# Uneven split of the expert hidden width in the down projection, with the small remainder packed as high and low halves on one set of partitions

A Trainium2 kernel in raw Bass, reviewed for correctness before it was run.

## The reference

~~~python
import numpy as np
import jax
import jax.numpy as jnp
def _softmax(x, axis=-1):
    return jax.nn.softmax(x, axis=axis)
def _gelu(x):
    return jax.nn.gelu(x, approximate=True)
def _silu(x):
    return jax.nn.silu(x)
def _sigmoid(x):
    return jax.nn.sigmoid(x)
def _layernorm(x, axis=-1, eps=1e-05):
    m = jnp.mean(x, axis=axis, keepdims=True)
    v = jnp.var(x, axis=axis, keepdims=True)
    return (x - m) / jnp.sqrt(v + eps)
def _scatter_add(tgt, idx, src, axis=0):
    return tgt.at[idx].add(src)
def _segment_sum(src, seg, n):
    return jax.ops.segment_sum(src, seg, n)
kernel_name = 'mk_seq_preln_d1_jaxref_r8_9fbb9d'
def setup_inputs(seed: int=0):
    np.random.seed(seed)
    _w = jnp.asarray
    def _L0_attn_setup():
        import jax, jax.numpy as jnp
        import numpy as np
        import math
        EMBED_DIM = 256
        N_HEADS = 16
        HEAD_DIM = EMBED_DIM // N_HEADS
        THETA_BASE = 10000.0
        def _rope_freqs(seq_len):
            i = jnp.arange(HEAD_DIM // 2, dtype=jnp.float32)
            inv_freq = 1.0 / THETA_BASE ** (2.0 * i / HEAD_DIM)
            pos = jnp.arange(seq_len, dtype=jnp.float32)
            th = jnp.outer(pos, inv_freq)
            return (jnp.cos(th), jnp.sin(th))
        def _rope(t, cos, sin):
            b, h, s, d = t.shape
            tr = t.reshape(b, h, s, d // 2, 2)
            x0, x1 = (tr[..., 0], tr[..., 1])
            r0 = x0 * cos - x1 * sin
            r1 = x0 * sin + x1 * cos
            return jnp.stack([r0, r1], axis=-1).reshape(b, h, s, d)
        key = jax.random.key(seed)
        k1, k2, k3 = jax.random.split(key, 3)
        B, S = (2, 256)
        x = jax.random.normal(k1, (B, S, EMBED_DIM), jnp.float32)
        scale = EMBED_DIM ** (-0.5)
        Wqkv = jax.random.normal(k2, (EMBED_DIM, 3 * EMBED_DIM), jnp.float32) * scale
        Wo = jax.random.normal(k3, (EMBED_DIM, EMBED_DIM), jnp.float32) * scale
        return {'x': x, 'Wqkv': Wqkv, 'Wo': Wo}
    _L0_attn_in = _L0_attn_setup()
    def _L0_ffn_setup():
        import jax, jax.numpy as jnp
        import numpy as np
        DIM = 256
        INTER = 176
        E = 16
        TOPK = 4
        G = 4
        TOPK_G = 2
        N_SHARED = 2
        SHARED_INTER = N_SHARED * INTER
        ROUTE_SCALE = 1.0
        def _moe_forward(x, Wg, W1, W3, W2, Ws1, Ws3, Ws2):
            B, S, D = x.shape
            xt = x.reshape(-1, D)
            T = xt.shape[0]
            scores = jax.nn.softmax(xt @ Wg.T, axis=-1)
            sg = scores.reshape(T, G, E // G)
            group_scores = sg.max(axis=-1)
            gidx = jax.lax.top_k(group_scores, TOPK_G)[1]
            gmask = jax.nn.one_hot(gidx, G, dtype=jnp.float32).sum(axis=1) > 0
            masked = jnp.where(gmask[:, :, None], sg, -jnp.inf).reshape(T, E)
            topi = jax.lax.top_k(masked, TOPK)[1]
            weights = jnp.take_along_axis(scores, topi, axis=1) * ROUTE_SCALE
            combine = jnp.zeros((T, E), xt.dtype).at[jnp.arange(T)[:, None], topi].add(weights)
            h = jax.nn.silu(jnp.einsum('td,eid->eti', xt, W1)) * jnp.einsum('td,eid->eti', xt, W3)
            expert_out = jnp.einsum('eti,edi->etd', h, W2)
            y = jnp.einsum('etd,te->td', expert_out, combine)
            z = jax.nn.silu(xt @ Ws1.T) * (xt @ Ws3.T) @ Ws2.T
            return (y + z).reshape(B, S, D)
        key = jax.random.key(seed)
        ks = jax.random.split(key, 8)
        s = 0.02
        x = jax.random.normal(ks[0], (1, 256, DIM), dtype=jnp.float32)
        Wg = jax.random.normal(ks[1], (E, DIM), dtype=jnp.float32) * s
        W1 = jax.random.normal(ks[2], (E, INTER, DIM), dtype=jnp.float32) * s
        W3 = jax.random.normal(ks[3], (E, INTER, DIM), dtype=jnp.float32) * s
        W2 = jax.random.normal(ks[4], (E, DIM, INTER), dtype=jnp.float32) * s
        Ws1 = jax.random.normal(ks[5], (SHARED_INTER, DIM), dtype=jnp.float32) * s
        Ws3 = jax.random.normal(ks[6], (SHARED_INTER, DIM), dtype=jnp.float32) * s
        Ws2 = jax.random.normal(ks[7], (DIM, SHARED_INTER), dtype=jnp.float32) * s
        return {'x': x, 'Wg': Wg, 'W1': W1, 'W3': W3, 'W2': W2, 'Ws1': Ws1, 'Ws3': Ws3, 'Ws2': Ws2}
    _L0_ffn_in = _L0_ffn_setup()
    _d = {'L0_attn_x': _L0_attn_in['x'], 'L0_attn_Wqkv': _L0_attn_in['Wqkv'], 'L0_attn_Wo': _L0_attn_in['Wo'], 'L0_ffn_Wg': _L0_ffn_in['Wg'], 'L0_ffn_W1': _L0_ffn_in['W1'], 'L0_ffn_W3': _L0_ffn_in['W3'], 'L0_ffn_W2': _L0_ffn_in['W2'], 'L0_ffn_Ws1': _L0_ffn_in['Ws1'], 'L0_ffn_Ws3': _L0_ffn_in['Ws3'], 'L0_ffn_Ws2': _L0_ffn_in['Ws2']}
    _x0 = _d['L0_attn_x']
    _d['L0_attn_x'] = jax.random.normal(jax.random.fold_in(jax.random.key(seed), 1), (16, 256, 256), dtype=_x0.dtype)
    del _x0
    return _d
def reference(L0_attn_x, L0_attn_Wqkv, L0_attn_Wo, L0_ffn_Wg, L0_ffn_W1, L0_ffn_W3, L0_ffn_W2, L0_ffn_Ws1, L0_ffn_Ws3, L0_ffn_Ws2):
    def _L0_attn_ref(x, Wqkv, Wo):
        import jax, jax.numpy as jnp
        import numpy as np
        import math
        EMBED_DIM = 256
        N_HEADS = 16
        HEAD_DIM = EMBED_DIM // N_HEADS
        THETA_BASE = 10000.0
        def _rope_freqs(seq_len):
            i = jnp.arange(HEAD_DIM // 2, dtype=jnp.float32)
            inv_freq = 1.0 / THETA_BASE ** (2.0 * i / HEAD_DIM)
            pos = jnp.arange(seq_len, dtype=jnp.float32)
            th = jnp.outer(pos, inv_freq)
            return (jnp.cos(th), jnp.sin(th))
        def _rope(t, cos, sin):
            b, h, s, d = t.shape
            tr = t.reshape(b, h, s, d // 2, 2)
            x0, x1 = (tr[..., 0], tr[..., 1])
            r0 = x0 * cos - x1 * sin
            r1 = x0 * sin + x1 * cos
            return jnp.stack([r0, r1], axis=-1).reshape(b, h, s, d)
        B, S, E = x.shape
        H, D = (N_HEADS, E // N_HEADS)
        qkv = x @ Wqkv
        q, k, v = jnp.split(qkv, 3, axis=-1)
        heads = lambda t: t.reshape(B, S, H, D).transpose(0, 2, 1, 3)
        q, k, v = (heads(q), heads(k), heads(v))
        cos, sin = _rope_freqs(S)
        q = _rope(q, cos, sin)
        k = _rope(k, cos, sin)
        scores = jnp.einsum('bhqd,bhkd->bhqk', q, k) / math.sqrt(D)
        causal = jnp.tril(jnp.ones((S, S), dtype=bool))
        scores = jnp.where(causal, scores, -jnp.inf)
        attn = jax.nn.softmax(scores, axis=-1)
        op = jnp.einsum('bhqk,bhkd->bhqd', attn, v)
        op = op.transpose(0, 2, 1, 3).reshape(B, S, E)
        return op @ Wo
    def _L0_ffn_ref(x, Wg, W1, W3, W2, Ws1, Ws3, Ws2):
        import jax, jax.numpy as jnp
        import numpy as np
        DIM = 256
        INTER = 176
        E = 16
        TOPK = 4
        G = 4
        TOPK_G = 2
        N_SHARED = 2
        SHARED_INTER = N_SHARED * INTER
        ROUTE_SCALE = 1.0
        def _moe_forward(x, Wg, W1, W3, W2, Ws1, Ws3, Ws2):
            B, S, D = x.shape
            xt = x.reshape(-1, D)
            T = xt.shape[0]
            scores = jax.nn.softmax(xt @ Wg.T, axis=-1)
            sg = scores.reshape(T, G, E // G)
            group_scores = sg.max(axis=-1)
            gidx = jax.lax.top_k(group_scores, TOPK_G)[1]
            gmask = jax.nn.one_hot(gidx, G, dtype=jnp.float32).sum(axis=1) > 0
            masked = jnp.where(gmask[:, :, None], sg, -jnp.inf).reshape(T, E)
            topi = jax.lax.top_k(masked, TOPK)[1]
            weights = jnp.take_along_axis(scores, topi, axis=1) * ROUTE_SCALE
            combine = jnp.zeros((T, E), xt.dtype).at[jnp.arange(T)[:, None], topi].add(weights)
            h = jax.nn.silu(jnp.einsum('td,eid->eti', xt, W1)) * jnp.einsum('td,eid->eti', xt, W3)
            expert_out = jnp.einsum('eti,edi->etd', h, W2)
            y = jnp.einsum('etd,te->td', expert_out, combine)
            z = jax.nn.silu(xt @ Ws1.T) * (xt @ Ws3.T) @ Ws2.T
            return (y + z).reshape(B, S, D)
        return _moe_forward(x, Wg, W1, W3, W2, Ws1, Ws3, Ws2)
    x = L0_attn_x
    x = x + _L0_attn_ref(_layernorm(x, axis=-1), L0_attn_Wqkv, L0_attn_Wo)
    x = x + _L0_ffn_ref(_layernorm(x, axis=-1), L0_ffn_Wg, L0_ffn_W1, L0_ffn_W3, L0_ffn_W2, L0_ffn_Ws1, L0_ffn_Ws3, L0_ffn_Ws2)
    return x
_drawn_inputs = setup_inputs
def setup_inputs(seed=0):
    import zlib
    import numpy as np
    out = dict(_drawn_inputs(seed))
    spreads = {}
    factors = {'L0_ffn_Wg': 8.0,
     'L0_ffn_W1': 8.0,
     'L0_ffn_W3': 8.0,
     'L0_ffn_W2': 8.0,
     'L0_ffn_Ws1': 2.945,
     'L0_ffn_Ws3': 2.918,
     'L0_ffn_Ws2': 2.919}
    for name, (base, spread) in spreads.items():
        noise = np.random.default_rng([zlib.crc32(name.encode()), seed]).standard_normal(out[name].shape)
        drawn = base * np.exp(spread * noise) if base else spread * noise
        out[name] = jnp.asarray(drawn.astype(out[name].dtype))
    for name, factor in factors.items():
        out[name] = (out[name] * factor).astype(out[name].dtype)
    return out
~~~

## The kernel before

This version passed the check below.

Parts that the change does not touch are left out, as marked.

~~~python
from contextlib import ExitStack
import concourse.bass as bass
from concourse import mybir
F32 = mybir.dt.float32
F32R = mybir.dt.float32r
BF16 = mybir.dt.bfloat16
I32 = mybir.dt.int32
U32 = mybir.dt.uint32
ALU = mybir.AluOpType
ACT = mybir.ActivationFunctionType
AX = mybir.AxisListType
P = 128
B, S, D = 16, 256, 256
H, HD = 16, 16
PAIRS = HD // 2
TPB = S // P
KT = D // P
T = B * S
NT = T // P
E, TOPK = 16, 4
G, TOPG = 4, 2
I = 176
IC = 88
NC_E = I // IC
SI = 352
NC_S = SI // IC
EPS = 1e-5
VW = 32
HALVES = (slice(0, H // 2), slice(H // 2, H))
SLOT = HD
SLOTS = 3
KB = SLOTS * SLOT
HI_SLOTS, LO_SLOT = ((0, 1), (0, 2)), (2, 1)
ODD, MAXROW = 64, 112
UNITS, PASS = 6, 3
TOKEN = D + E
ROW = D + E + 4
NACC = 3
WE = KT * SI + NC_E * D
NEG = -1e30
CAP = T + P
NBLK = T * TOPK // P + E - 1
NX, NV, NPT, NXN = 5, 3, 2, 4
LOADS = 4
NXB, NYB, NST, NW = 6, 6, 4, 10
NF, TF = 8, 4
PASSES = ((0, 0), (0, 1), (1, 0))
class Waits:
    def __init__(self, eng):
        self.eng, self.reached = eng, {}
    def wait_ge(self, sem, value):
        if value > self.reached.get(id(sem), 0):
            self.eng.wait_ge(sem, value)
            self.reached[id(sem)] = value
STAGES = {
    "attend": ((2.13, 2.82), 19, 20),
    "maxima": ((1.2, 2.08), 19, 19),
    "project": ((0, 0.673), 18, 23),
    "mix": ((2.85, 3.9), 22, 23),
    "shared": ((4.092, 4.97), 16, 17),
    "route": ((5.023, 6.4), 39, 39),
    "load": ((-1, -0.99), 1, 1),
}
TAKES = {
    "project": {7: ["xT"], 10: ["q0"], 12: ["q1"], 15: ["v"]},
    "maxima": {**{k: [f"m{k}"] for k in range(UNITS)}, 7: ["mT0"],
# ... lines 67 to 72 left out
GIVES = {
# ... lines 74 to 113 left out
ON_ATTEND, ON_MIX = 9, 12
EXPERT_STEPS = (5 * ON_ATTEND, 5 * ON_MIX, 5 * ON_MIX + 1)
def layer_kernel(nc, a, out):
    ctx = ExitStack()
    with ctx:
        part1 = ExitStack()
        def sb(name, shape, dt, scope=None):
            return (scope or ctx).enter_context(nc.sbuf_tensor(name, shape, dt))
        def sb1(name, shape, dt):
            return sb(name, shape, dt, part1)
        def sem(name):
            return ctx.enter_context(nc.semaphore(name))
        def sems(name, n):
            return [sem(f"{name}{i}") for i in range(n)]
        qk_scr = nc.dram_tensor("qk_scr", (B, 2, SLOTS, 2, P, S), F32).ap()
        rows_scr = nc.dram_tensor("rows_scr", (E * CAP, ROW), F32).ap()
        acc_scr = [nc.dram_tensor(f"acc_scr{i}", (T + P, D), F32).ap() for i in range(NACC)]
        bank = [ctx.enter_context(nc.psum_tensor(f"bank{i}", [P, 512], F32)) for i in range(8)]
        SCORES, OUT = (5, 6), 7
# ... lines 133 to 154 left out
        off_t = sb("off_t", [P, NBLK], I32)
        def pair(name, shape, scope=part1):
            return [sb(f"{name}_{p}", shape, F32R, scope) for p in ("hi", "lo")]
        wqkv = pair("wqkv", [P, KT, 3 * D])
# ... lines 159 to 195 left out
        rows_of = [sb1(f"rows_of{i}", [P, TPB, TOPK], I32) for i in range(2)]
        lmax = sb1("lmax", [P, TPB], F32)
        lsum = sb1("lsum", [P, TPB], F32)
        score = sb1("score", [P, TPB, E], F32)
        g8 = sb1("g8", [P, TPB, 8], F32)
        gtop = sb1("gtop", [P, TPB, 8], F32)
        gidx = sb1("gidx", [P, TPB, 8], U32)
        gidf = sb1("gidf", [P, TPB, TOPG], F32)
        geq = sb1("geq", [P, TPB, TOPG, G], F32)
        gsel = sb1("gsel", [P, TPB, G], F32)
        masked = sb1("masked", [P, TPB, E], F32)
        etop = sb1("etop", [P, TPB, 8], F32)
        eidx = sb1("eidx", [P, TPB, 8], U32)
        eidf = sb1("eidf", [P, TPB, TOPK], F32)
        onehot = sb1("onehot", [P, TPB, TOPK, E], F32)
        picks = sb1("picks", [P, TPB, E], BF16)
        place = sb1("place", [P, TPB, E], F32)
        placed = sb1("placed", [P, TPB, TOPK, E], F32)
        part1.close()
        part2 = ExitStack()
        def sb2(name, shape, dt):
            return sb(name, shape, dt, part2)
        st = [sb2(f"st{i}", [P, WE], F32) for i in range(NST)]
        wexp = sb2("wexp", [P, E * 2 * WE], F32R)
        xb = [sb2(f"xb{i}", [P, ROW], F32) for i in range(NXB)]
        xbT = [pair(f"xbT{i}", [P, KT, P], part2) for i in range(2)]
        silu = sb2("silu", [P, I], F32)
        up = [sb2(f"up{i}", [P, I], F32) for i in range(2)]
        upT = [pair(f"upT{i}", [IC, NC_E, P], part2) for i in range(2)]
        yb = [sb2(f"yb{i}", [P, D], F32) for i in range(NYB)]
        picked = sb2("picked", [P, E], F32)
        weight = [sb2(f"weight{i}", [P, 1], F32) for i in range(NW)]
        token = [sb2(f"token{i}", [P, 1], I32) for i in range(NW)]
        part2.close()
        part3 = ExitStack()
        acc = [[sb(f"acc{i}_{k}", [P, TF, D], F32, part3) for k in range(NACC)] for i in range(NF)]
        part3.close()
        d_const, d_zero, d_stage, d_tail = (sem(f"d_{x}") for x in ("const", "zero", "stage", "tail"))
        d_scr = sems("d_scr", 2)
        d_w = sems("d_w", NST)
        d_x = sems("d_x", NX)
        d_stack = [sems(f"d_stack{i}_", 2) for i in range(2)]
        d_nmax = [sems(f"d_nmax{i}_", 2) for i in range(2)]
        d_base = sems("d_base", 2)
        d_rows = sems("d_rows", NXN)
        d_xb = sems("d_xb", NXB)
        d_add = sems("d_add", NACC)
        d_acc = sems("d_acc", NF)
        d_out = sems("d_out", NF)
        s_const, s_identb = sem("s_const"), sem("s_identb")
        s_stats, s_aggr, s_veps, s_rstd, s_shift, s_norm = (
            sems(f"s_{x}", 2) for x in ("stats", "aggr", "veps", "rstd", "shift", "norm"))
        (s_xn_turned, s_xT_hi, s_xT, s_qk, s_v, s_rope_ab, s_rope_sub, s_rope_add, s_vhat, s_qk_hi,
         s_qk_lo) = (sem(f"s_{x}") for x in ("xn_turned", "xT_hi", "xT", "qk", "v", "rope_ab", "rope_sub",
                                             "rope_add", "vhat", "qk_hi", "qk_lo"))
        s_raw, s_max, s_max_turned, s_nmax_hi, s_nmax = (
# ... lines 252 to 268 left out
        ROUTE = 22
        PICKED, PLACED = 18, 20
        TAB_OFF, TAB_ROW, TAB_PICKS = 11, 14, 15
        FILLED = 17 + NXN + 2 * NV
        CONSTS = FILLED + 4
# ... lines 274 to 306 left out
        WEIGHTS = (("wqkv", wqkv, P), ("wo", wo, P), ("wsg", wsg, P), ("ws2", ws2, IC))
# ... lines 308 to 314 left out
        def sync_program(e):
# ... lines 316 to 346 left out
            def stack(b, half):
                w.wait_ge(s_const, FILLED + 2 * (b % 2) + 2)
                w.wait_ge(s_scores, 4 * PASS * (b - 2) + 2 * PASS * (half + 1))
                for qk in range(2):
                    w.wait_ge(d_scr[qk], 48 * (b + 1))
                    rows = qk_scr[b, qk].rearrange("s r (p h) t -> (s r p) h t", h=H)
                    for quad in range(2):
                        first = 8 * half + 4 * quad
                        to = (first, 4 * half)[qk]
                        e.dma_start((qst, kst)[qk][b % 2][ODD * quad:ODD * quad + KB, to:to + 4, :].bitcast(F32),
                                    rows[:, first:first + 4, :]).then_inc(d_stack[b % 2][half], 16)
            def maxima(b, k):
                if k not in (9, 18):
# ... lines 360 to 372 left out
            def load_expert(x):
                w.wait_ge(s_wexp, x - NST + 1)
                e.dma_start(st[x % NST][:], a["wexp"][x]).then_inc(d_w[x % NST], 16)
            def load_experts(k):
                if k == 0:
# ... lines 378 to 450 left out
        def tensor_program(e):
# ... lines 452 to 465 left out
            def project(b, k):
# ... lines 467 to 470 left out
                elif k in (10, 12):
# ... lines 472 to 475 left out
                    for two in range(2):
                        col = (2 * qk + two) * P
                        ins = product(ps[:, two * S:(two + 1) * S], lambda s, k: wqkv[s][:, k, col:col + P],
                                      lambda m, k: xT[m][:, k, :], KT)
                    ins.then_inc(s_qk)
                elif k == 15:
                    ps = free_bank(w, "project", b, "v")
                    for i in range(TPB):
                        ins = product(ps[:, i * D:(i + 1) * D], lambda s, k: xT[s][:, k, i * P:(i + 1) * P],
                                      lambda m, k: wqkv[m][:, k, 2 * D:3 * D], KT)
                    ins.then_inc(s_v)
            def raw_scores(b, j):
                half, h, n, i = maxima_unit(j)
# ... lines 489 to 497 left out
                e.matmul(ps[:].rearrange("p (h k) -> p h k", h=n)[:, :, i * P:(i + 1) * P], ident_b[:],
                         mask_b[:, 0:n, :], start=False, stop=True, skip_group_check=True).then_inc(s_raw)
            def maxima(b, k):
                if k in range(UNITS):
# ... lines 502 to 510 left out
            def values(b, g):
# ... lines 512 to 515 left out
                for kt in range(2):
                    for j in range(4):
                        mov = pt[:, 0:3:2, j, :] if kt == 0 else pt[:, 1, j, :]
                        ins = e.matmul(bank[OUT][32 * j:32 * j + VW, kt * P:S], vhat[b % NV][:, kt, 4 * g + j, :], mov,
                                       start=(kt == 0), stop=(kt == 1), skip_group_check=True)
                ins.then_inc(s_pv)
            def attend(b, k):
                g, r = divmod(k, 4)
                q, k_ = qst[b % 2], kst[b % 2]
                if k < 16 and r < PASS:
# ... lines 526 to 531 left out
                    for j in range(heads):
                        h = 4 * g + first + j
                        ins = e.matmul(bank[SCORES[n % 2]][:, j * width:(j + 1) * width],
                                       k_[0:MAXROW + 2, pair_of(h), kt * P:(kt + 1) * P], q[0:MAXROW + 2, h, kt * P:S],
                                       start=(j == 0), stop=(j == heads - 1), skip_group_check=True)
                    ins.then_inc(s_scores)
                elif k < 16 and g:
                    values(b, g - 1)
                elif k == 18:
                    values(b, 3)
            def mix(b, k):
                if k in (0, 1):
# ... lines 544 to 546 left out
                    for g in range(4):
                        ins = e.transpose(ps[:, g * P:(g + 1) * P], oT[b % 2][:, g, i * P:(i + 1) * P], ident[:])
                    ins.then_inc(s_o_turned)
                elif k == 6:
                    ps = free_bank(w, "mix", b, "oT")
                    w.wait_ge(s_o, 2 * b + 2)
                    turn(ps, o_sb).then_inc(s_oTn_turned)
                elif k == 10:
# ... lines 555 to 557 left out
                    for i in range(TPB):
                        ins = product(ps[:, i * D:(i + 1) * D], lambda s, k: oTn[s][:, k, i * P:(i + 1) * P],
                                      lambda m, k: wo[m][:, k, :], KT)
                    ins.then_inc(s_wo)
                elif k == 20:
                    ps = free_bank(w, "mix", b, "x2T")
                    w.wait_ge(s_norm[1], 2 * b + 2)
                    turn(ps, xn2[b % NXN]).then_inc(s_x2_turned)
            def gate_up(b, i, f):
# ... lines 567 to 570 left out
                product(ps[:, 0:width], lambda s, k: x2T[b % 2][s][:, k, i * P:(i + 1) * P],
                        lambda m, k: wsg[m][:, k, c0:c0 + width], KT).then_inc(s_gate_up[i])
            def turn_hid(b, i, f):
                ps = free_bank(w, "shared", b, f"h{i}{f}")
                w.wait_ge(s_hid[i], 2 * b + f + 1)
                for c in range(2):
                    ins = e.transpose(ps[0:IC, c * P:(c + 1) * P], hid[i][:, c * IC:(c + 1) * IC], ident[:])
                ins.then_inc(s_hid_turned[i])
            def down(b, i):
                ps = free_bank(w, "shared", b, f"y{i}")
# ... lines 581 to 597 left out
            def route(b, k):
# ... lines 599 to 604 left out
                for dst, left, right, start, stop in (
# ... lines 606 to 608 left out
                    ins = e.matmul(ps[:, dst * E:(dst + 1) * E], left, right, start=start, stop=stop,
                                   skip_group_check=True)
                ins.then_inc(s_ranked)
            for stage, b, k in order:
                if stage == "project":
# ... lines 614 to 640 left out
            def fetch_weights(j):
                w.wait_ge(s_tab, TAB_OFF)
                for i, reg in enumerate(load_registers(e, "offset", off_t[0:1, j:min(j + LOADS, NBLK)])):
                    at[j + i] = e.snap(reg, min_val=0, max_val=(E - 1) * 2 * WE)
            def weights(j, m, first, n, rows):
                return wexp[0:rows, bass.ds(at[j] + m * WE + first, n)]
            def turn_rows(j):
                ps = bank[(0, 1)[j % 2]]
                w.wait_ge(d_xb[j % NXB], 16 * (j // NXB + 1))
                w.wait_ge(s_xbT, j - 1)
                if j < 2:
                    w.wait_ge(s_tab, TAB_PICKS)
                for k in range(KT):
                    ins = e.transpose(ps[:, k * P:(k + 1) * P], xb[j % NXB][:, k * P:(k + 1) * P], ident[:])
                ins.then_inc(s_xb_turned)
            def hidden(j):
                ps = bank[(2, 3)[j % 2]]
                w.wait_ge(s_xbT, j + 1)
                w.wait_ge(s_wexp, E)
                w.wait_ge(s_up, j - 1)
                product(ps[:, 0:SI], lambda s, k: xbT[j % 2][s][:, k, :], lambda m, k: weights(j, m, k * SI, SI, P), KT
                        ).then_inc(s_hidden)
                if j + 1 < NBLK and (j + 1) % LOADS == 0:
                    fetch_weights(j + 1)
            def turn_hidden(j):
                ps = bank[(4, 5)[j % 2]]
                w.wait_ge(s_up, j + 1)
                w.wait_ge(s_upT, j - 1)
                w.wait_ge(s_exp, 4 * PASS * B)
                for c in range(NC_E):
                    ins = e.transpose(ps[0:IC, c * P:(c + 1) * P], up[j % 2][:, c * IC:(c + 1) * IC], ident[:])
                ins.then_inc(s_up_turned)
            def result(j):
                ps = bank[(6, 7)[j % 2]]
                w.wait_ge(s_upT, j + 1)
                w.wait_ge(s_yb, j - 1)
                w.wait_ge(s_oT, 4 * B)
                product(ps[:, 0:D], lambda s, k: upT[j % 2][s][:, k, :],
                        lambda m, k: weights(j, m, KT * SI + k * D, D, IC), NC_E).then_inc(s_y)
            fetch_weights(0)
            for s in range(NBLK + 3):
                if s < NBLK:
                    turn_rows(s)
                if 0 <= s - 1 < NBLK:
                    hidden(s - 1)
                if 0 <= s - 2 < NBLK:
                    turn_hidden(s - 2)
                if 0 <= s - 3 < NBLK:
                    result(s - 3)
        def scalar_program(e):
            w = Waits(e)
            def norm(b, which, src, dst):
                for i in range(TPB):
                    e.activation(dst[:, i, 0:D], src[:, i, :], ACT.Identity, bias=shift[which][:, i:i + 1],
                                 scale=rstd[which][:, i:i + 1]).then_inc(s_norm[which])
            def view4(ps):
                return ps[:, 0:KT * S].rearrange("p (k s) -> p k s", k=KT)
            def project(b, k):
                if k == 6:
                    w.wait_ge(s_shift[0], b + 1)
                    w.wait_ge(s_xn_turned, b)
                    w.wait_ge(d_x[b % NX], 16 * (b // NX + 1))
                    norm(b, 0, x_in[b % NX], xn)
                elif k == 8:
                    w.wait_ge(s_xn_turned, b + 1)
                    w.wait_ge(s_v, b)
                    e.activation(xT[0][:], view4(of_bank("project", b, "xT")), ACT.Copy).then_inc(s_xT_hi)
                elif k == 17:
                    w.wait_ge(s_v, b + 1)
# ... lines 710 to 715 left out
                elif k in (13, 16):
# ... lines 717 to 719 left out
                    w.wait_ge(d_scr[qk], 48 * b)
                    e.activation(ropeds[0][:, qk, :, :], roped[:, qk, :, :], ACT.Copy).then_inc(s_qk_hi)
            def maxima(b, k):
                if k not in (8, 17):
# ... lines 724 to 730 left out
            def copy_out(b, g):
                w.wait_ge(s_pv, 4 * b + g + 1)
                w.wait_ge(s_o_turned, 2 * (b - 2) + 2)
                e.activation(oT[b % 2][:, g, :], bank[OUT][:, 0:S], ACT.Copy).then_inc(s_oT)
            def attend(b, k):
                g, r = divmod(k, 4)
# ... lines 737 to 754 left out
            def mix(b, k):
                if k == 7:
                    w.wait_ge(s_oTn_turned, b + 1)
                    w.wait_ge(s_wo, b)
                    e.activation(oTn[0][:], view4(of_bank("mix", b, "oT")), ACT.Copy).then_inc(s_oTn_hi)
                elif k == 19:
                    w.wait_ge(s_shift[1], b + 1)
# ... lines 762 to 765 left out
                elif k == 21:
                    w.wait_ge(s_x2_turned, b + 1)
                    w.wait_ge(s_gate_up[0], 2 * (b - 2) + 2)
                    w.wait_ge(s_gate_up[1], 2 * (b - 2) + 2)
                    e.activation(x2T[b % 2][0][:], view4(of_bank("mix", b, "x2T")), ACT.Copy).then_inc(s_x2T_hi)
            def gate(b, i, f):
                ps = of_bank("shared", b, f"u{i}{f}")
# ... lines 773 to 775 left out
                if f == 0:
                    w.wait_ge(s_route, ROUTE * (b - 2) + 5)
                    e.activation(lg[b % 2][:, i, :], ps[:, 2 * I:2 * I + E], ACT.Copy).then_inc(s_lg[i])
            def hid_hi(b, i, f):
                ps = of_bank("shared", b, f"h{i}{f}")
# ... lines 781 to 783 left out
                e.activation(hidT[i][0][:, 2 * f:2 * f + 2, :],
                             ps[0:IC, 0:2 * P].rearrange("p (c t) -> p c t", c=2), ACT.Copy).then_inc(s_hidT_hi[i])
            def shared(b, k):
                if k in (4, 9):
# ... lines 788 to 798 left out
            def weights_hi(i):
                dst, view = WEIGHTS[i][1], weight_views(*WEIGHTS[i])[0]
                w.wait_ge(d_stage, 16 * (i + 1))
                e.activation(dst[0][:], view, ACT.Copy).then_inc(s_w_hi)
            def expert_hi(x):
                w.wait_ge(d_w[x % NST], 16 * (x // NST + 1))
                e.activation(wexp[:, 2 * x * WE:(2 * x + 1) * WE], st[x % NST][:], ACT.Copy).then_inc(s_wexp_hi)
            for stage, b, k in order:
                if stage == "project":
# ... lines 808 to 826 left out
                        w.wait_ge(s_causal, 4 * B)
                        w.wait_ge(s_nmax, 2 * B)
                        for i in range(2):
                            for half in range(2):
                                w.wait_ge(d_nmax[i][half], 32 * (B // 2))
                    expert_hi(k // 5)
            for x in range(ON_MIX, E):
                if x == ON_MIX:
                    w.wait_ge(s_base[0], B)
                    w.wait_ge(s_base[1], B)
                    for i in range(2):
                        w.wait_ge(d_base[i], 16 * (B // 2))
                expert_hi(x)
            for i in range(NXN):
                w.wait_ge(d_rows[i], 128 * (B // NXN))
            def turned_hi(j):
                w.wait_ge(s_xb_turned, j + 1)
                w.wait_ge(s_hidden, j - 1)
                e.activation(xbT[j % 2][0][:], bank[(0, 1)[j % 2]][:, 0:KT * P].rearrange("p (k t) -> p k t", k=KT),
                             ACT.Copy).then_inc(s_xbT_hi)
            def hidden(j):
                w.wait_ge(s_hidden, j + 1)
                w.wait_ge(s_up, j)
                e.activation(silu[:], bank[(2, 3)[j % 2]][:, 0:I], ACT.Silu).then_inc(s_silu)
            def hidden_hi(j):
                w.wait_ge(s_up_turned, j + 1)
                w.wait_ge(s_y, j - 1)
                e.activation(upT[j % 2][0][:],
                             bank[(4, 5)[j % 2]][0:IC, 0:NC_E * P].rearrange("p (c t) -> p c t", c=NC_E), ACT.Copy
                             ).then_inc(s_upT_hi)
            def result(j):
                w.wait_ge(s_y, j + 1)
                w.wait_ge(s_weight, j + 1)
                if j >= NYB:
                    w.wait_ge(d_add[(j - NYB) % NACC], 16 * ((j - NYB) // NACC + 1))
                e.activation(yb[j % NYB][:], bank[(6, 7)[j % 2]][:, 0:D], ACT.Copy, scale=weight[j % NW][:]
                             ).then_inc(s_yb)
            for s in range(NBLK + 3):
                if s < NBLK:
                    turned_hi(s)
                if 0 <= s - 1 < NBLK:
                    hidden(s - 1)
                if 0 <= s - 2 < NBLK:
                    hidden_hi(s - 2)
                if 0 <= s - 3 < NBLK:
                    result(s - 3)
            out_rows = out.rearrange("b s d -> (b s) d")
            for f in range(NF):
                rows = slice(f * TF * P, (f + 1) * TF * P)
                w.wait_ge(s_sum, f + 1)
                e.dma_start(out_rows[rows, :].rearrange("(p n) d -> p n d", n=TF), acc[f][0][:]
                            ).then_inc(d_out[f], 16)
        def vector_program(e):
            w = Waits(e)
            def lo_of(pair_, src):
                return e.tensor_tensor(pair_[1], src, pair_[0].bitcast(F32), ALU.subtract)
            def view4(ps):
                return ps[:, 0:KT * S].rearrange("p (k s) -> p k s", k=KT)
            def moments(b, which, src, k):
# ... lines 886 to 895 left out
                elif k == 5:
                    w.wait_ge(s_rstd[which], b + 1)
                    e.scalar_tensor_tensor(out=shift[which][:], in0=mv[which][:, :, 0], scalar=-1.0,
                                           in1=rstd[which][:], op0=ALU.mult, op1=ALU.mult).then_inc(s_shift[which])
            def project(b, k):
                if k == 0:
# ... lines 902 to 906 left out
                elif k == 9:
                    w.wait_ge(s_xT_hi, b + 1)
                    lo_of([u[:] for u in xT], view4(of_bank("project", b, "xT"))).then_inc(s_xT)
                elif k in (11, 14):
                    qk = (k - 11) // 3
# ... lines 912 to 916 left out
                    for dst, table in ((rope_a, cos_t), (rope_b, sin_t)):
                        ins = e.tensor_tensor(dst[:], both, bc(table[:].rearrange("p (o s) -> p o s", o=1), [P, 2, S]),
                                              ALU.mult)
                    ins.then_inc(s_rope_ab)
                elif k in (15, 17):
                    qk = (k - 15) // 2
                    w.wait_ge(s_qk_hi, 2 * b + qk + 1)
                    w.wait_ge(d_scr[qk], 48 * b)
                    lo_of([u[:, qk, :, :] for u in ropeds], roped[:, qk, :, :]).then_inc(s_qk_lo)
            def maximum(b, j):
                half, h, n, i = maxima_unit(j)
# ... lines 928 to 931 left out
            def maxima(b, k):
# ... lines 933 to 936 left out
                elif k in (9, 18):
                    half = (k - 9) // 9
                    w.wait_ge(s_nmax_hi, 2 * b + half + 1)
                    e.scalar_tensor_tensor(
                        out=nmax[:, half, 1, :], in0=of_bank("maxima", b, f"mT{half}")[0:H, 0:P], scalar=-1.0,
                        in1=nmax[:, half, 0, :].bitcast(F32), op0=ALU.mult, op1=ALU.subtract).then_inc(s_nmax)
            def mix(b, k):
                if k in (2, 3):
# ... lines 945 to 953 left out
                elif k == 8:
                    w.wait_ge(s_oTn_hi, b + 1)
                    lo_of([u[:] for u in oTn], view4(of_bank("mix", b, "oT"))).then_inc(s_oTn)
                elif k == 11:
                    w.wait_ge(s_wo, b + 1)
# ... lines 959 to 970 left out
                elif k == 22:
                    w.wait_ge(s_x2T_hi, b + 1)
                    lo_of([u[:] for u in x2T[b % 2]], view4(of_bank("mix", b, "x2T"))).then_inc(s_x2T)
            def gated(b, i, f):
                ps = of_bank("shared", b, f"u{i}{f}")
# ... lines 976 to 978 left out
                e.scalar_tensor_tensor(out=gate_u[i][:], in0=gate_t[i][:], scalar=1.0, in1=ps[:, 0:I], op0=ALU.add,
                                       op1=ALU.mult).then_inc(s_gate[i])
                w.wait_ge(s_gate[i], 2 * b + f + 1)
                w.wait_ge(s_hid_turned[i], 2 * b + f)
                e.scalar_tensor_tensor(out=hid[i][:], in0=gate_u[i][:], scalar=0.5, in1=ps[:, I:2 * I], op0=ALU.mult,
                                       op1=ALU.mult).then_inc(s_hid[i])
            def hid_lo(b, i, f):
                w.wait_ge(s_hidT_hi[i], 2 * b + f + 1)
                view = of_bank("shared", b, f"h{i}{f}")[0:IC, 0:2 * P].rearrange("p (c t) -> p c t", c=2)
                lo_of([u[:, 2 * f:2 * f + 2, :] for u in hidT[i]], view).then_inc(s_hidT[i])
            def add_base(b, i):
                w.wait_ge(s_shared[i], b + 1)
# ... lines 991 to 1006 left out
            def route(b, k):
# ... lines 1008 to 1026 left out
                elif k == 5:
                    w.wait_ge(s_route, at + 4)
                    e.tensor_tensor(score[:], logits[:], bc(lsum[:].rearrange("p (i o) -> p i o", o=1), [P, TPB, E]),
                                    ALU.mult).then_inc(s_route)
                elif k == 6:
                    w.wait_ge(s_route, at + 5)
# ... lines 1033 to 1053 left out
                elif k == 12:
                    w.wait_ge(s_route, at + 11)
                    e.tensor_tensor(mview, by_group, bc(gsel[:].rearrange("p i (g o) -> p i g o", o=1),
                                                        [P, TPB, G, E // G]), ALU.mult).then_inc(s_route)
                elif k == 13:
                    w.wait_ge(s_route, at + 12)
# ... lines 1060 to 1083 left out
                elif k == 19:
                    w.wait_ge(s_route, at + 18)
                    w.wait_ge(s_token, b + 1)
                    e.tensor_tensor(x2[:, :, D:D + E], score[:], picks[:], ALU.mult).then_inc(s_route)
                elif k == 21:
                    w.wait_ge(s_ranked, b + 1)
# ... lines 1090 to 1093 left out
                elif k == 22:
                    w.wait_ge(s_route, at + 20)
                    e.tensor_tensor(placed[:], onehot[:], bc(place[:].rearrange("p i (k e) -> p i k e", k=1), full2),
                                    ALU.mult).then_inc(s_route)
                elif k == 23:
                    w.wait_ge(s_route, at + 21)
# ... lines 1100 to 1102 left out
            def weights_lo(i):
                dst, view = WEIGHTS[i][1], weight_views(*WEIGHTS[i])[0]
                w.wait_ge(s_w_hi, i + 1)
                lo_of([u[:] for u in dst], view).then_inc(s_w)
            def expert_lo(x):
                w.wait_ge(s_wexp_hi, x + 1)
                lo_of([wexp[:, (2 * x + m) * WE:(2 * x + m + 1) * WE] for m in range(2)], st[x % NST][:]
                      ).then_inc(s_wexp)
            w.wait_ge(s_const, 6)
            e.tensor_copy(ident_b[:], ident[:]).then_inc(s_identb)
            for stage, b, k in order:
                if stage == "project":
# ... lines 1115 to 1131 left out
            e.tensor_tensor(tail[:], cb[0:1, 0:E], region[0:1, :], ALU.add).then_inc(s_tab)
            e.tensor_scalar(nblk_i[:], cb[0:E, P:2 * P], P / 2 - 0.5, 1.0 / P, ALU.add, ALU.mult).then_inc(s_tab)
            w.wait_ge(s_tab, 2)
            e.tensor_copy(nblk[:], nblk_i[:]).then_inc(s_tab)
# ... lines 1136 to 1138 left out
            w.wait_ge(s_tab, 5)
            e.tensor_scalar(wrap[:], blk[:], total[:], total[:], ALU.is_ge, ALU.mult).then_inc(s_tab)
            e.tensor_scalar(beyond[:], blk[:], total[:], None, ALU.is_ge).then_inc(s_tab)
            w.wait_ge(s_tab, 7)
# ... lines 1143 to 1147 left out
            w.wait_ge(s_tab, 10)
            e.tensor_scalar(off_t[:], expert[:], float(2 * WE), None, ALU.mult).then_inc(s_tab)
            e.tensor_tensor(row_f[:], blk[:], eb[:, NBLK:2 * NBLK], ALU.subtract).then_inc(s_tab)
            w.wait_ge(s_tab, 12)
            e.tensor_scalar(row_f[:], row_f[:], float(P), None, ALU.mult).then_inc(s_tab)
            w.wait_ge(s_tab, 13)
            e.scalar_tensor_tensor(out=row_t[:], in0=expert[:], scalar=float(CAP), in1=row_f[:], op0=ALU.mult,
                                   op1=ALU.add).then_inc(s_tab)
            e.scalar_tensor_tensor(out=picks_of[:], in0=beyond[:], scalar=float(E), in1=expert[:], op0=ALU.mult,
                                   op1=ALU.add).then_inc(s_tab)
            for x in range(ON_MIX, E):
                expert_lo(x)
            for i in range(NXN):
                w.wait_ge(d_rows[i], 128 * (B // NXN))
            def gathered(j):
                x = xb[j % NXB]
                w.wait_ge(d_xb[j % NXB], 16 * (j // NXB + 1))
                if j >= NW:
                    w.wait_ge(d_add[(j - NW) % NACC], 16 * ((j - NW) // NACC + 1))
                e.tensor_copy(token[j % NW][:], x[:, TOKEN:TOKEN + 1].bitcast(I32)).then_inc(s_tok)
                w.wait_ge(s_tab, TAB_PICKS)
                w.wait_ge(s_weight, j)
                e.scalar_tensor_tensor(out=picked[:], in0=iota_e[:], scalar=picks_of[:, j:j + 1], in1=x[:, D:D + E],
                                       op0=ALU.is_equal, op1=ALU.mult).then_inc(s_picked)
                w.wait_ge(s_xbT_hi, j + 1)
                lo_of([u[:] for u in xbT[j % 2]],
                      bank[(0, 1)[j % 2]][:, 0:KT * P].rearrange("p (k t) -> p k t", k=KT)).then_inc(s_xbT)
                w.wait_ge(s_picked, j + 1)
                w.wait_ge(s_yb, j - NW + 1)
                e.tensor_reduce(weight[j % NW][:], picked[:], AX.X, ALU.add).then_inc(s_weight)
            def hidden(j):
                w.wait_ge(s_silu, j + 1)
                w.wait_ge(s_up_turned, j - 1)
                e.tensor_tensor(up[j % 2][:], silu[:], bank[(2, 3)[j % 2]][:, I:SI], ALU.mult).then_inc(s_up)
            def hidden_lo(j):
                w.wait_ge(s_upT_hi, j + 1)
                lo_of([u[:] for u in upT[j % 2]],
                      bank[(4, 5)[j % 2]][0:IC, 0:NC_E * P].rearrange("p (c t) -> p c t", c=NC_E)).then_inc(s_upT)
            def sum_of(f):
                w.wait_ge(s_part, f + 1)
                e.tensor_tensor(acc[f][0][:], acc[f][0][:], acc[f][1][:], ALU.add).then_inc(s_sum)
            for s in range(NBLK + 2):
                if s < NBLK:
                    gathered(s)
                if 0 <= s - 1 < NBLK:
                    hidden(s - 1)
                if 0 <= s - 2 < NBLK:
                    hidden_lo(s - 2)
            for f in range(NF):
                w.wait_ge(d_acc[f], 16 * NACC)
                e.tensor_tensor(acc[f][1][:], acc[f][1][:], acc[f][2][:], ALU.add).then_inc(s_part)
                if f:
                    sum_of(f - 1)
            sum_of(NF - 1)
        def gpsimd_program(e):
            w = Waits(e)
            exact = dict(allow_small_or_imprecise_dtypes=True)
            e.memset(zero[:], 0.0).then_inc(s_const)
            w.wait_ge(s_const, 1)
            e.iota(zero[:, TOKEN:TOKEN + 1].bitcast(I32), pattern=[[1, 1]], base=T, channel_multiplier=1
                   ).then_inc(s_const)
            e.iota(blk[:], pattern=[[1, NBLK]], base=0, channel_multiplier=0, **exact).then_inc(s_const)
            e.memset(ident[:], 0.0).then_inc(s_const)
            e.memset(half_pow[:], -0.5).then_inc(s_const)
            w.wait_ge(s_const, 5)
# ... lines 1213 to 1306 left out
            @block.scalar
            def _(eng):
                scalar_program(eng)
            @block.vector
            def _(eng):
                vector_program(eng)
            @block.gpsimd
            def _(eng):
                gpsimd_program(eng)
            @block.tensor
            def _(eng):
                tensor_program(eng)
def kernel(L0_attn_x, L0_attn_Wqkv, L0_attn_Wo, L0_ffn_Wg, L0_ffn_W1, L0_ffn_W3, L0_ffn_W2, L0_ffn_Ws1, L0_ffn_Ws3,
           L0_ffn_Ws2):
    import numpy as np
    import concourse.bacc as bacc
    from concourse.bass_utils import run_bass_kernel_spmd
    inv = (1.0 / 10000.0 ** (2.0 * np.arange(PAIRS, dtype=np.float32) / HD)).astype(np.float32)
    angle = np.repeat(np.outer(inv, np.arange(S, dtype=np.float32)).astype(np.float32), H, axis=0)
    w = np.asarray(L0_attn_Wqkv)
    cols = np.arange(D).reshape(H, PAIRS, 2).transpose(2, 1, 0).reshape(-1)
    order = np.concatenate([cols, D + cols, np.arange(2 * D, 3 * D)])
    s1, s3 = np.asarray(L0_ffn_Ws1).T, np.asarray(L0_ffn_Ws3).T
    w1, w3, w2 = (np.asarray(v).transpose(0, 2, 1) for v in (L0_ffn_W1, L0_ffn_W3, L0_ffn_W2))
    wexp = np.zeros((E, P, WE), np.float32)
    wexp[:, :, :KT * SI] = (np.concatenate([w1, w3], axis=2).reshape(E, KT, P, SI).transpose(0, 2, 1, 3)
                            .reshape(E, P, KT * SI))
    wexp[:, :IC, KT * SI:] = w2.reshape(E, NC_E, IC, D).transpose(0, 2, 1, 3).reshape(E, IC, NC_E * D)
    arrays = {
        "x": np.ascontiguousarray(L0_attn_x),
        "wqkv": np.ascontiguousarray(w[:, order]),
        "wo": np.ascontiguousarray(L0_attn_Wo),
        "wsg": np.ascontiguousarray(np.concatenate([s1[:, :I], s3[:, :I], np.asarray(L0_ffn_Wg).T, s1[:, I:], s3[:, I:]],
                                                   axis=1)),
        "ws2": np.ascontiguousarray(np.asarray(L0_ffn_Ws2).T),
        "wexp": wexp,
        "rope_cos": np.cos(angle).astype(np.float32),
        "rope_sin": np.sin(angle).astype(np.float32),
    }
    nc = bacc.Bacc("TRN2", target_bir_lowering=False, num_devices=1)
    aps = {n: nc.dram_tensor(f"in_{n}", v.shape, mybir.dt.from_np(v.dtype), kind="ExternalInput").ap()
           for n, v in arrays.items()}
    out = nc.dram_tensor("out_0", (B, S, D), F32, kind="ExternalOutput").ap()
    layer_kernel(nc, aps, out)
    r = run_bass_kernel_spmd(nc, [{f"in_{n}": v for n, v in arrays.items()}], core_ids=[0])
    return r.results[0]["out_0"]
~~~

## The change

The expert down projection contracts over 176 hidden columns, held so far as two chunks of 88, each needing three float32r passes, six matmuls per block. The change splits them 112 + 64 and stores the 64-wide remainder twice across 128 partitions: high parts on partitions 0–63 and low parts on 64–127, against weights duplicated the same way. The remainder then needs two matmuls, so a block takes five. The vector engine writes the duplicate columns before the transpose, and the low parts replace the duplicated high parts in place.

~~~diff
--- before.py
+++ after.py
@@ -20,9 +20,9 @@
 E, TOPK = 16, 4
 G, TOPG = 4, 2
 I = 176
 IC = 88
-NC_E = I // IC
+IA, IB = 112, 64
 SI = 352
 NC_S = SI // IC
 EPS = 1e-5
 VW = 32
@@ -35,9 +35,9 @@
 UNITS, PASS = 6, 3
 TOKEN = D + E
 ROW = D + E + 4
 NACC = 3
-WE = KT * SI + NC_E * D
+WE = KT * SI + 2 * D
 NEG = -1e30
 CAP = T + P
 NBLK = T * TOPK // P + E - 1
 NX, NV, NPT, NXN = 5, 3, 2, 4
@@ -219,10 +219,11 @@
         wexp = sb2("wexp", [P, E * 2 * WE], F32R)
         xb = [sb2(f"xb{i}", [P, ROW], F32) for i in range(NXB)]
         xbT = [pair(f"xbT{i}", [P, KT, P], part2) for i in range(2)]
         silu = sb2("silu", [P, I], F32)
-        up = [sb2(f"up{i}", [P, I], F32) for i in range(2)]
-        upT = [pair(f"upT{i}", [IC, NC_E, P], part2) for i in range(2)]
+        up = [sb2(f"up{i}", [P, I + IB], F32) for i in range(2)]
+        upT = [sb2(f"upT{i}", [P, 2, P], F32R) for i in range(2)]
+        upT_lo = [sb2(f"upT_lo{i}", [IA, P], F32R) for i in range(2)]
         yb = [sb2(f"yb{i}", [P, D], F32) for i in range(NYB)]
         picked = sb2("picked", [P, E], F32)
         weight = [sb2(f"weight{i}", [P, 1], F32) for i in range(NW)]
         token = [sb2(f"token{i}", [P, 1], I32) for i in range(NW)]
@@ -666,18 +667,24 @@
                 ps = bank[(4, 5)[j % 2]]
                 w.wait_ge(s_up, j + 1)
                 w.wait_ge(s_upT, j - 1)
                 w.wait_ge(s_exp, 4 * PASS * B)
-                for c in range(NC_E):
-                    ins = e.transpose(ps[0:IC, c * P:(c + 1) * P], up[j % 2][:, c * IC:(c + 1) * IC], ident[:])
-                ins.then_inc(s_up_turned)
+                e.transpose(ps[:, 0:P], up[j % 2][:, 0:P], ident[:])
+                e.transpose(ps[:, P:2 * P], up[j % 2][:, IA:IA + 2 * IB], ident[:]).then_inc(s_up_turned)
             def result(j):
                 ps = bank[(6, 7)[j % 2]]
                 w.wait_ge(s_upT, j + 1)
                 w.wait_ge(s_yb, j - 1)
                 w.wait_ge(s_oT, 4 * B)
-                product(ps[:, 0:D], lambda s, k: upT[j % 2][s][:, k, :],
-                        lambda m, k: weights(j, m, KT * SI + k * D, D, IC), NC_E).then_inc(s_y)
+                hi, lo = upT[j % 2], upT_lo[j % 2]
+                first = [weights(j, m, KT * SI, D, IA) for m in range(2)]
+                rest = [weights(j, m, KT * SI + D, D, P) for m in range(2)]
+                parts = ((hi[0:IA, 0, :], first[0]), (hi[0:IA, 0, :], first[1]), (lo[:], first[0]),
+                         (hi[:, 1, :], rest[0]), (hi[:, 1, :], rest[1]))
+                for n, (left, right) in enumerate(parts):
+                    ins = e.matmul(ps[:, 0:D], left, right, start=n == 0, stop=n == len(parts) - 1,
+                                   skip_group_check=True)
+                ins.then_inc(s_y)
             fetch_weights(0)
             for s in range(NBLK + 3):
                 if s < NBLK:
                     turn_rows(s)
@@ -850,11 +857,10 @@
                 e.activation(silu[:], bank[(2, 3)[j % 2]][:, 0:I], ACT.Silu).then_inc(s_silu)
             def hidden_hi(j):
                 w.wait_ge(s_up_turned, j + 1)
                 w.wait_ge(s_y, j - 1)
-                e.activation(upT[j % 2][0][:],
-                             bank[(4, 5)[j % 2]][0:IC, 0:NC_E * P].rearrange("p (c t) -> p c t", c=NC_E), ACT.Copy
-                             ).then_inc(s_upT_hi)
+                e.activation(upT[j % 2][:], bank[(4, 5)[j % 2]][:, 0:2 * P].rearrange("p (c t) -> p c t", c=2),
+                             ACT.Copy).then_inc(s_upT_hi)
             def result(j):
                 w.wait_ge(s_y, j + 1)
                 w.wait_ge(s_weight, j + 1)
                 if j >= NYB:
@@ -1177,13 +1183,16 @@
                 e.tensor_reduce(weight[j % NW][:], picked[:], AX.X, ALU.add).then_inc(s_weight)
             def hidden(j):
                 w.wait_ge(s_silu, j + 1)
                 w.wait_ge(s_up_turned, j - 1)
-                e.tensor_tensor(up[j % 2][:], silu[:], bank[(2, 3)[j % 2]][:, I:SI], ALU.mult).then_inc(s_up)
+                ps = bank[(2, 3)[j % 2]]
+                e.tensor_tensor(up[j % 2][:, 0:I], silu[:], ps[:, I:SI], ALU.mult)
+                e.tensor_tensor(up[j % 2][:, I:I + IB], silu[:, IA:I], ps[:, I + IA:SI], ALU.mult).then_inc(s_up)
             def hidden_lo(j):
                 w.wait_ge(s_upT_hi, j + 1)
-                lo_of([u[:] for u in upT[j % 2]],
-                      bank[(4, 5)[j % 2]][0:IC, 0:NC_E * P].rearrange("p (c t) -> p c t", c=NC_E)).then_inc(s_upT)
+                ps, hi = bank[(4, 5)[j % 2]], upT[j % 2]
+                lo_of((hi[0:IA, 0, :], upT_lo[j % 2][:]), ps[0:IA, 0:P])
+                lo_of((hi[IB:P, 1, :], hi[IB:P, 1, :]), ps[IB:P, P:2 * P]).then_inc(s_upT)
             def sum_of(f):
                 w.wait_ge(s_part, f + 1)
                 e.tensor_tensor(acc[f][0][:], acc[f][0][:], acc[f][1][:], ALU.add).then_inc(s_sum)
             for s in range(NBLK + 2):
@@ -1330,9 +1339,10 @@
     w1, w3, w2 = (np.asarray(v).transpose(0, 2, 1) for v in (L0_ffn_W1, L0_ffn_W3, L0_ffn_W2))
     wexp = np.zeros((E, P, WE), np.float32)
     wexp[:, :, :KT * SI] = (np.concatenate([w1, w3], axis=2).reshape(E, KT, P, SI).transpose(0, 2, 1, 3)
                             .reshape(E, P, KT * SI))
-    wexp[:, :IC, KT * SI:] = w2.reshape(E, NC_E, IC, D).transpose(0, 2, 1, 3).reshape(E, IC, NC_E * D)
+    wexp[:, :IA, KT * SI:KT * SI + D] = w2[:, :IA]
+    wexp[:, :IB, KT * SI + D:] = wexp[:, IB:, KT * SI + D:] = w2[:, IA:]
     arrays = {
         "x": np.ascontiguousarray(L0_attn_x),
         "wqkv": np.ascontiguousarray(w[:, order]),
         "wo": np.ascontiguousarray(L0_attn_Wo),
~~~

## The check

The check is the build for the chip, then a run in the instruction-level simulator with its race detector on. The run must end, and the outputs must be finite and agree with the reference within bounds. The ways it can end:

A. it passes
B. a data race: two accesses to the same memory (SBUF, PSUM or DRAM) that nothing orders, a PSUM bank conflict among them
C. a semaphore race: a wait that different increments can meet, or an increment or clear that is not ordered with a wait and can change what the wait sees
D. deadlock or hang: instructions wait on each other for ever, whether the build finds the cycle, the simulator stops, or the run times out
E. NaN or inf turns up in an output or on the way
F. wrong values: finite, but they differ from the reference by more than the check allows
G. a read of memory that was never written or still holds another tile's data, or an access out of bounds
H. the build refuses the kernel: no space, an operand or instruction that the hardware rules do not allow, or a check of the builder such as low-precision accumulation
I. the chip stops the program with an error

## The review, before the run

**Indices and layout.** `up` is now `[P, I + IB]`, 240 columns.
- The first multiply fills 0:176. The second fills 176:240 from `silu[:, IA:I]` and `ps[:, I + IA:SI]`, which is 112:176 against 288:352, 64 columns each.
- The second transpose reads `up[:, IA:IA + 2 * IB]`, columns 112:240. Partitions 0–63 therefore hold hidden 112–175, and 64–127 hold them again.
- The first transpose reads 0:128. Its rows 112–127 are copied into `upT` but no matmul reads them. All 240 columns are written before either transpose.

**Weights.** `WE` stays 704 + 512 = 1216, so `off_t`, the `snap` bound and `st` keep their sizes.
- On the host, `w2[:, :IA]` is (16, 112, 256) into columns 704:960.
- `w2[:, IA:]` is (16, 64, 256) and goes to both halves of 960:1216.
- `weights(j, m, KT * SI + D, D, P)` ends at 1216, inside its block. Rows 112–127 of the first part are zeros and are not read.

**Arithmetic.** The first chunk gives hi·Whi + hi·Wlo + lo·Whi. On the packed chunk, `rest[0]` gives hi·Whi + lo·Whi and `rest[1]` gives hi·Wlo + lo·Wlo. The extra lo·lo term only improves accuracy. `start` is set on n = 0 alone and all five matmuls write the same `ps[:, 0:D]`, so the accumulation is sound.

**In-place low part (least trusted place).** `lo_of((hi[IB:P, 1, :], hi[IB:P, 1, :]), ps[IB:P, P:2 * P])` computes ps − hi into hi.
- Input and output are the same elements at the same pattern, as in `sum_of`.
- Every operand starts at partition 64 and covers 64. One input is PSUM and the other SBUF, so the two-SBUF-input hang in the Trainium skill's "VectorE: DVE Perf Modes" does not apply.
- The other subtraction touches only plane 0, `upT_lo` and the PSUM bank, which both only read, so the two need no order between them.

**One increment for two vector instructions.** `s_up` and `s_upT` still rise once per block, on the second instruction. The accepted version already relied on this with the two rope multiplies and `ins.then_inc(s_rope_ab)`. The counts in all waits are unchanged.

**Reuse of buffers.**
- `upT[j % 2]`: ACT rewrites it after `s_y >= j - 1`, so `result(j-2)` has finished. That result waited for `s_upT >= j - 1`, which covers the vector engine's read and its new write.
- `upT_lo[j % 2]`: the vector engine writes after `s_upT_hi >= j + 1`, which follows the same `s_y` wait.
- `up[j % 2]`: guarded by `s_up_turned >= j - 1`.
- `silu`: ACT waits for `s_up >= j`, now raised after both multiplies.
- Banks 4/5: the transposes wait for `s_upT >= j - 1`. ACT reads first, then the vector engine after `s_upT_hi`, so no two engines meet there. Four quadrants are used instead of three, but ordering is still by bank.
- Banks 2/3: `s_up >= j - 1` covers both reads.

**Space and overlay.** `up` grows by 512 bytes per partition in total. `upT` with `upT_lo` takes 3072 instead of 4096. The total falls by 512, so it fits. `yb`, `picked`, `weight` and `token` move 512 bytes down over part 1 storage. Their writers run after the `d_rows` waits, and the vector engine also follows `expert_lo(12..15)`, which follows ACT's `s_base` and `d_base` waits. The shift opens no unordered overlap.

**Hardware rules.** Matmul operands are float32r on both sides and written as float32r. K = 112 from partition 0 resembles the existing K = 114 in `attend`. Output is 256 fp32 columns, under the one-bank limit in the skill's "PSUM — Partial Sum Buffer". Reusing `first[0]` in two matmuls reuses only an access pattern built on a snapped value.

**Residual doubt.** `NC_E` is deleted and some lines are not shown. Every visible use is replaced, and the shared expert uses `NC_S`.

Chances: A 92%, B 2%, C 0.5%, D 0.5%, E 0.5%, F 1.5%, G 1%, H 1.5%, I 0.5%.
Forecast: A.

## The result

The version passed the check. It also gave the right result on a Trainium2 chip.

## An earlier try

An earlier version of this change was refused by the build:

~~~text
AssertionError: matmul: the stationary operand (lhsT) lowers to [[176, 128], [0, 2], [1, 64]], which must be a [K, M] pattern with exactly one free dimension (got 3 dims including the partition dim); slice or rearrange lhsT so its free dims merge (the compiler back end: "RHS AP can only have one free dimension")
  line 1324, in layer_kernel: @block.tensor
  line 1326, in _: tensor_program(eng)
  line 695, in tensor_program: turn_hidden(s - 2)
  line 673, in turn_hidden: e.transpose(ps[:, P:2 * P], bc(rest, [P, 2, IB]), ident[:]).then_inc(s_up_turned)
~~~

From that version to this one:

~~~diff
--- before.py
+++ after.py
@@ -214,19 +214,19 @@
         part1.close()
         part2 = ExitStack()
         def sb2(name, shape, dt):
             return sb(name, shape, dt, part2)
         st = [sb2(f"st{i}", [P, WE], F32) for i in range(NST)]
         wexp = sb2("wexp", [P, E * 2 * WE], F32R)
         xb = [sb2(f"xb{i}", [P, ROW], F32) for i in range(NXB)]
         xbT = [pair(f"xbT{i}", [P, KT, P], part2) for i in range(2)]
         silu = sb2("silu", [P, I], F32)
-        up = [sb2(f"up{i}", [P, I], F32) for i in range(2)]
+        up = [sb2(f"up{i}", [P, I + IB], F32) for i in range(2)]
         upT = [sb2(f"upT{i}", [P, 2, P], F32R) for i in range(2)]
         upT_lo = [sb2(f"upT_lo{i}", [IA, P], F32R) for i in range(2)]
         yb = [sb2(f"yb{i}", [P, D], F32) for i in range(NYB)]
         picked = sb2("picked", [P, E], F32)
         weight = [sb2(f"weight{i}", [P, 1], F32) for i in range(NW)]
         token = [sb2(f"token{i}", [P, 1], I32) for i in range(NW)]
         part2.close()
         part3 = ExitStack()
         acc = [[sb(f"acc{i}_{k}", [P, TF, D], F32, part3) for k in range(NACC)] for i in range(NF)]
@@ -663,20 +663,19 @@
                         ).then_inc(s_hidden)
                 if j + 1 < NBLK and (j + 1) % LOADS == 0:
                     fetch_weights(j + 1)
             def turn_hidden(j):
                 ps = bank[(4, 5)[j % 2]]
                 w.wait_ge(s_up, j + 1)
                 w.wait_ge(s_upT, j - 1)
                 w.wait_ge(s_exp, 4 * PASS * B)
                 e.transpose(ps[:, 0:P], up[j % 2][:, 0:P], ident[:])
-                rest = up[j % 2][:, IA:I].rearrange("p (o c) -> p o c", o=1)
-                e.transpose(ps[:, P:2 * P], bc(rest, [P, 2, IB]), ident[:]).then_inc(s_up_turned)
+                e.transpose(ps[:, P:2 * P], up[j % 2][:, IA:IA + 2 * IB], ident[:]).then_inc(s_up_turned)
             def result(j):
                 ps = bank[(6, 7)[j % 2]]
                 w.wait_ge(s_upT, j + 1)
                 w.wait_ge(s_yb, j - 1)
                 w.wait_ge(s_oT, 4 * B)
                 hi, lo = upT[j % 2], upT_lo[j % 2]
                 first = [weights(j, m, KT * SI, D, IA) for m in range(2)]
                 rest = [weights(j, m, KT * SI + D, D, P) for m in range(2)]
                 parts = ((hi[0:IA, 0, :], first[0]), (hi[0:IA, 0, :], first[1]), (lo[:], first[0]),
@@ -1179,19 +1178,21 @@
                 w.wait_ge(s_xbT_hi, j + 1)
                 lo_of([u[:] for u in xbT[j % 2]],
                       bank[(0, 1)[j % 2]][:, 0:KT * P].rearrange("p (k t) -> p k t", k=KT)).then_inc(s_xbT)
                 w.wait_ge(s_picked, j + 1)
                 w.wait_ge(s_yb, j - NW + 1)
                 e.tensor_reduce(weight[j % NW][:], picked[:], AX.X, ALU.add).then_inc(s_weight)
             def hidden(j):
                 w.wait_ge(s_silu, j + 1)
                 w.wait_ge(s_up_turned, j - 1)
-                e.tensor_tensor(up[j % 2][:], silu[:], bank[(2, 3)[j % 2]][:, I:SI], ALU.mult).then_inc(s_up)
+                ps = bank[(2, 3)[j % 2]]
+                e.tensor_tensor(up[j % 2][:, 0:I], silu[:], ps[:, I:SI], ALU.mult)
+                e.tensor_tensor(up[j % 2][:, I:I + IB], silu[:, IA:I], ps[:, I + IA:SI], ALU.mult).then_inc(s_up)
             def hidden_lo(j):
                 w.wait_ge(s_upT_hi, j + 1)
                 ps, hi = bank[(4, 5)[j % 2]], upT[j % 2]
                 lo_of((hi[0:IA, 0, :], upT_lo[j % 2][:]), ps[0:IA, 0:P])
                 lo_of((hi[IB:P, 1, :], hi[IB:P, 1, :]), ps[IB:P, P:2 * P]).then_inc(s_upT)
             def sum_of(f):
                 w.wait_ge(s_part, f + 1)
                 e.tensor_tensor(acc[f][0][:], acc[f][0][:], acc[f][1][:], ALU.add).then_inc(s_sum)
             for s in range(NBLK + 2):
~~~

## Why

The evidence is one refused build, the passing checks of the version before and of this one, and one result on a chip. The earlier try was refused by the build. This version passed the check and gave the right result on a chip. No wait was removed in any run, so the slips named below are not run.

**Doubling the 64 columns.** The packed chunk needs hidden columns 112–175 on partitions 0–63 and again on 64–127. The earlier try asked one transpose for this with `bc(rest, [P, 2, IB])`. The build refused it: the stationary operand lowered to `[[176, 128], [0, 2], [1, 64]]`, which has two free dimensions. Now `up` is `[P, I + IB]`, and the copy lies in columns 176–239, right behind the originals. `up[j % 2][:, IA:IA + 2 * IB]` is therefore one unit-step run over columns 112–239. The other stationary operands, `hi[0:IA, 0, :]`, `lo[:]` and `hi[:, 1, :]`, also have one free dimension each.

**Two multiplies, one increment.** The second multiply reads `silu[:, IA:I]` and `ps[:, I + IA:SI]`, not the columns of `up` that the first one has just written. The two write disjoint columns and neither reads the other's output. `s_up` rises once per block, on the later instruction of one in-order queue, as the accepted code already does with `s_rope_ab`. Copying the new columns out of `up` would have been a read after write on one engine with no wait. The Trainium skill's page "VectorE: DVE Perf Modes" measures such reads as stale on trn2. The same page describes the 128 partition lanes of the datapath as independent pipelines; the subtraction on partitions 64–127 reads its values there, so here the duplicate is in place before it.

**In-place low part.** `lo_of((hi[IB:P, 1, :], hi[IB:P, 1, :]), ps[IB:P, P:2 * P])` reads and writes the same elements on partitions 64–127.
- ACT's copy comes first: `w.wait_ge(s_upT_hi, j + 1)`.
- The tensor engine reads later: `w.wait_ge(s_upT, j + 1)`.
- ACT fills the slot again two blocks on, after `w.wait_ge(s_y, j - 1)`. For block j that means the result of block j − 2 is done, and that result had itself waited for the vector write.

The sister subtraction reads plane 0 and the PSUM bank and writes `upT_lo`; it does not touch plane 1. Had the in-place subtraction started at partition 0, it would have turned the high half into low parts and lost both products of the high part.

**Reads of written data.** ACT copies all 128 partitions of both planes. The first transpose takes `up[j % 2][:, 0:P]`, not `0:IA`, so rows 112–127 of plane 0 are written although no matmul uses them. With 112 columns, ACT would have copied whatever the bank held there.

**The sum.** Columns 704–959 of `wexp` hold the first 112 rows of `w2`. The chained assignment puts the last 64 rows on both partition halves of columns 960–1215. Three matmuls give hi·Whi + hi·Wlo + lo·Whi. Two more give all four products of the remainder. `start=n == 0` opens the sum once. Had only partitions 0–63 been filled, the low part of the activations would have met zeros.

**Sizes.** `WE` stays 704 + 512 = 1216, so `off_t` and the `snap` bound need no change. `up` grows by 512 bytes per partition, while `upT` with `upT_lo` falls from 4096 to 3072.

**Not settled.** The runs do not show the error margin, what the lo·lo term is worth, the gain in time from five matmuls instead of six, or which single wait is indispensable.

## On a chip

A simulator pass leaves open whether two unfenced vector instructions under one increment, and a float32r subtraction written over its own input, behave alike on silicon; the result states that this version was right on a Trainium2 chip. That closes the question for that run only. It rests on the stated result and the code; no repeated chip runs are shown.

## The review in hindsight

The forecast was right. The deciding step was taking the in-place low part as the least trusted place and closing it: the same elements at the same pattern, partitions 64–127 for every operand, and a refill by ACT only after `s_y >= j - 1`. The column count 112:240 and the two weight halves settled the values, and the sum of bytes settled the space.

There is one real gap. The "Hardware rules" paragraph checked K, dtype and output width, but not that a stationary operand, outside `perf_mode=DoubleRow`, may have only one free dimension. That is the rule the build enforced on the earlier try. The review had the fact that satisfies it, columns 112:240 as one run, but used it only for layout.

The paragraph on one increment for two instructions also leaned on the rope precedent. That precedent supports the single increment on the later instruction. The paragraph left out what the code adds: the second multiply reads `silu` and `ps`, never `up`, so no data passes between the two that would need a wait. The line that the lo·lo term "only improves accuracy" was asserted without numbers; the pass shows only that the result stays within bounds.

## What to carry to other kernels

When data must appear twice in a transpose or matmul, check how the stationary operand lowers: outside the fp8 `perf_mode=DoubleRow` the build accepts exactly one free dimension, so a step-0 broadcast over a block is refused there, while a second copy stored next to the first is one run. When one vector instruction becomes two under a single increment, check that the two write disjoint elements and that neither reads the other's output; a same-engine read after write without a wait, for one, can be stale. For an in-place update, check that input and output cover the same elements on the same partitions, and that the next refill waits for the last reader.
